# A change to a kernel

A Trainium2 kernel in Tile. Each change is traced through the code before it is run; then its result is given, and at the end why.

## The inputs

From the reference program:

~~~python
kernel_name = 'mk_adaln_attn_ffn_d2_seqx_r4_6bc801'
~~~

The reference program's inputs, by name, type and shape:

~~~text
x: float32 [2, 1024, 256]
itok_B_0_6: int32 [2]
itok_B_0_7: int32 [2]
itok_Sx32_0_1023: int32 [1024, 32]
condB_uprev: float32 [2]
itok_B_0_8: int32 [2]
mask_SxS_bk0: bool [1024, 1024]
mask_Sx32_bk1: bool [1024, 32]
L0_cond_down_w: float32 [8, 256, 128]
L0_cond_down_b: float32 [8, 128]
L0_cond_up_w: float32 [8, 128, 256]
L0_cond_up_b: float32 [8, 256]
L0_cond_ln_g: float32 [8, 256]
L0_cond_ln_b: float32 [8, 256]
L0_attn_key: float32 [4, 256, 256]
L0_attn_value: float32 [4, 256, 256]
L0_attn_time_maa_x: float32 [256]
L0_attn_time_maa_w: float32 [256]
L0_attn_time_maa_k: float32 [256]
L0_attn_time_maa_v: float32 [256]
L0_attn_time_maa_r: float32 [256]
L0_attn_time_maa_w1: float32 [256, 128]
L0_attn_time_maa_w2: float32 [4, 32, 256]
L0_attn_time_decay: float32 [256]
L0_attn_time_decay_w1: float32 [256, 64]
L0_attn_time_decay_w2: float32 [64, 256]
L0_attn_time_faaaa: float32 [4, 64]
L0_attn_W_r: float32 [256, 256]
L0_attn_W_k: float32 [256, 256]
L0_attn_W_v: float32 [256, 256]
L0_attn_W_o: float32 [256, 256]
L0_attn_ln_w: float32 [256]
L0_attn_ln_b: float32 [256]
L0_cond2_W1: float32 [256, 1024]
L0_cond2_b1: float32 [1024]
L0_cond2_W2: float32 [1024, 192]
L0_cond2_b2: float32 [192]
L0_cond2_We: float32 [8, 1024, 64]
L0_cond2_be: float32 [8, 64]
L0_ffn_Wg: float32 [256, 8]
L0_ffn_W1: float32 [8, 256, 1024]
L0_ffn_b1: float32 [8, 1024]
L0_ffn_W2: float32 [8, 1024, 256]
L0_ffn_b2: float32 [8, 256]
L1_cond_Wq: float32 [256, 256]
L1_cond_bq: float32 [256]
L1_cond_Wk: float32 [256, 256]
L1_cond_bk: float32 [256]
L1_cond_Wv: float32 [256, 256]
L1_cond_bv: float32 [256]
L1_cond_Wo: float32 [256, 256]
L1_cond_bo: float32 [256]
L1_attn_Wq: float32 [256, 16, 64]
L1_attn_Wk: float32 [256, 16, 64]
L1_attn_Wv: float32 [256, 16, 64]
L1_attn_Wo: float32 [16, 64, 256]
L1_cond2_W1: float32 [10, 256, 64]
L1_cond2_b1: float32 [10, 64]
L1_cond2_W2: float32 [10, 64, 256]
L1_cond2_b2: float32 [10, 256]
L1_cond2_gamma: float32 [10, 256]
L1_cond2_beta: float32 [10, 256]
L1_ffn_W_r: float32 [256, 256]
L1_ffn_W_k: float32 [256, 256]
L1_ffn_W_v: float32 [256, 256]
L1_ffn_mu_r: float32 [256]
L1_ffn_mu_k: float32 [256]
~~~

## The kernel

This version passes the check below. Parts that the changes do not touch are left out, as marked.

~~~python
from contextlib import ExitStack
import concourse.bass as bass
import concourse.tile as tile
from concourse import mybir
from concourse.ap import dram_disjoint_views
from concourse.masks import make_identity
from concourse._compat import with_exitstack
F32 = mybir.dt.float32
I32 = mybir.dt.int32
U8 = mybir.dt.uint8
AF = mybir.ActivationFunctionType
ALU = mybir.AluOpType
# ... lines 13 to 15 left out
P = 128
B = 2
S = 1024
T = B * S
C = 256
CK = 512
NCK = T // CK
NBLK = T // P
E = 8
CAP = 512
NSLOT = E * CAP
NEAR = 256
# ... lines 28 to 40 left out
    at, out = 0, {}
# ... lines 42 to 45 left out
WA, NWA = cols([("w1", 256), ("r", 512), ("k", 512), ("v", 512), ("o", 512), ("dw1", 256), ("w2", 256), ("dw2", 256)])
# ... lines 47 to 59 left out
        for j, step in enumerate(steps):
# ... lines 61 to 66 left out
def setup(k, ctx):
# ... lines 68 to 70 left out
    k.ident = cp.tile([P, P], F32, name="ident")
# ... lines 72 to 124 left out
def centre_weights(k, sp, pp, packed, table, n_wu, n_bu, mean=None, bank=dict(name="nv")):
# ... lines 126 to 137 left out
def inverse_root(k, sp, var, eps):
    std = sp.tile(list(var.shape), F32, name="nstd")
    k.nc.scalar.activation(std, var, AF.Sqrt, bias=k.eps[eps])
    rs = sp.tile(list(var.shape), F32, name="nrs")
    k.nc.vector.reciprocal(rs, std)
    return rs
def adapter_steps(k, sp, pp, x, ch, dst, tables, names, hid, direct=None):
# ... lines 145 to 153 left out
    def halves(t):
        if direct:
            return [t[:, c, :] for c in range(2)]
        both = sp.tile([P, CK], F32, name="both")
# ... lines 158 to 178 left out
    py = [pp.tile([P, CK], F32, name="ad", bufs=2) for c in range(2)]
    for c in range(2):
        hs = slice(0, hid) if hid == P else slice(c * hid, (c + 1) * hid)
        nc.tensor.matmul(py[c], lhsT=wu[hs, c * P : (c + 1) * P], rhs=z[hs], start=True, stop=True)
# ... lines 183 to 185 left out
    for cs in (slice(0, 1), slice(1, 2)) if direct else (slice(0, 2),):
# ... lines 187 to 199 left out
    rs = inverse_root(k, sp, pv, "ln")
# ... lines 201 to 220 left out
def tmix_in(k, x, r, kk, w, v):
# ... lines 222 to 224 left out
    W = {n: part(wa, WA, n, 2) for n in "rkv"}
# ... lines 226 to 232 left out
    ):
# ... lines 234 to 313 left out
        its = [dict(ch=ch) for ch in range(NCK)]
# ... lines 315 to 324 left out
def wkv(k, r, kk, w, v, y, x):
    nc, tc = k.nc, k.tc
    NC = S // P
    M = NC - 1
    H = P // 2
# ... lines 330 to 333 left out
    ):
# ... lines 335 to 342 left out
        def diagonal(pp, b, ru):
            for c in range(2):
                ps = [bank(pp, [P, NC, H]) for par in range(2)]
# ... lines 346 to 358 left out
        def level(pp, b, l):
            h = 1 << l
            ps = [bank(pp, [P, 2, NC, H // 2]) for par in range(2)]
# ... lines 362 to 387 left out
        def decay(sp, b, l):
# ... lines 389 to 392 left out
            rv = r[b].rearrange("p c (n two h) -> p (c n) two h", two=2, h=h)
            nc.gpsimd.tensor_mul(kv[:, :, 0, :], kv[:, :, 0, :], t2[:, :, 1].unsqueeze(2).to_broadcast([P, n, h]))
            nc.vector.tensor_mul(rv[:, :, 1, :], rv[:, :, 1, :], t2[:, :, 0].unsqueeze(2).to_broadcast([P, n, h]))
# ... lines 396 to 398 left out
        def last(pp, b):
            for c in range(2):
                ps = [bank(pp, [P, NC, H]) for par in range(2)]
                for ck in range(NC):
                    for par in range(2):
                        nc.tensor.matmul(
                            ps[par][halves[0], ck, :],
                            lhsT=kk[b][halves[par], c, ck * P : ck * P + H],
                            rhs=r[b][halves[par], c, ck * P + H : (ck + 1) * P],
                            start=True,
                            stop=True,
                        )
                for par, copy in enumerate((nc.scalar.copy, nc.vector.tensor_copy)):
                    copy(A[b][halves[0], par, c, :, H:P], ps[par][halves[0]])
            decay(ap, b, 6)
        def states(sp, b):
            kt = sp.tile([P, NC, C], F32, name="kt", bufs=1)
            for n in range(0, M, 2):
                e = min(n + 2, M)
                pk = qp.tile([P, 2, C], F32, name="pk")
                for ck in range(n, e):
                    for c in range(2):
                        nc.tensor.transpose(
                            pk[:, ck - n, c * P : (c + 1) * P], kk[b][:, c, ck * P : (ck + 1) * P], k.ident
                        )
                nc.scalar.copy(kt[:, n:e, :], pk[:, 0 : e - n, :])
            td = sp.tile([P, 2, H, M], F32, name="td")
            nc.gpsimd.memset(td, 0.0)
            nc.vector.tensor_copy(
                td[:, :, :, 1:M],
                tot[b].rearrange("p (c n) -> p c n", c=2)[:, :, 1:M].unsqueeze(2).to_broadcast([P, 2, H, M - 1]),
            )
            pd = sp.tile([P, 2, H, M], F32, name="pd", bufs=1)
            for c in range(2):
# ... lines 433 to 443 left out
                nc.scalar.copy(pd[:, c], pu[:, 0:M, :].rearrange("p n j -> p j n"))
# ... lines 445 to 448 left out
        def output(sp, b, st, n):
            py = [qp.tile([P, 2, 2, 2, H], F32, name=f"py{half}") for half in range(2)]
            for c in range(2):
                for i in range(2):
                    ck = n + i
                    for par in range(2):
                        o = c * P + par * H
                        for half, hs in enumerate(halves):
                            nc.tensor.matmul(
                                py[half][halves[par], c, i].rearrange("p a t -> p (a t)"),
# ... lines 459 to 464 left out
                    for own in range(2 if ck else 0):
                        for half, hs in enumerate(halves):
                            at = half if own == 0 else 1 - half
                            nc.tensor.matmul(
                                py[half][hs, c, i, own],
# ... lines 470 to 476 left out
            for a in range(2):
                t = sp.tile([P, 2, 2, H], F32, name="half")
                nc.scalar.copy(t, py[0][:, :, :, a])
                nc.vector.tensor_add(yv[:, :, :, a], t, py[1][:, :, :, 1 - a])
        with tiles(tc, name="wks", bufs=2) as sp, tiles(tc, name="wkp", bufs=1, space=PSUM) as pp:
# ... lines 482 to 490 left out
            for b in range(B):
                last(pp, b)
# ... lines 493 to 496 left out
        ):
# ... lines 498 to 500 left out
            for b in range(B):
                for n in range(0, NC, 2):
# ... lines 503 to 506 left out
                    if n % 4 == 2:
                        left.append(outs[(b * S + n * P) // CK])
# ... lines 509 to 511 left out
def tmix_out(k, sp, pp, y, x, ch):
# ... lines 513 to 523 left out
    rs = inverse_root(k, sp, pv, "gn")
    yield
    l = sp.tile([P, nb * 4, 64], F32, name="nl")
    nc.vector.tensor_copy(l, rs.unsqueeze(2).to_broadcast([P, nb * 4, 64]))
    yn = sp.tile([P, 2, CK], F32, name="yn", bufs=2)
    for c in range(2):
        pb = pp.tile([P, CK], F32, name="nb")
        for j in range(nb):
            at = (j * 2 + c) * 2
            nc.tensor.transpose(
                pb[:, j * P : (j + 1) * P], l[:, at : at + 2, :].rearrange("p g d -> p (g d)"), k.ident
# ... lines 535 to 545 left out
def cond2_0(k, x, o, choose, place):
# ... lines 547 to 551 left out
    ):
        end = len(C2CK) - 1
        for ch, (b0, nb) in enumerate(C2CK):
# ... lines 555 to 565 left out
            if 0 < ch < end:
                place(ch - 1)
            for c in range(2):
# ... lines 569 to 578 left out
                if ch == end and c == 0:
                    place(ch - 1)
            choose(ch)
        place(end)
def to_tokens(k, pp, src, blk, name):
    nc = k.nc
    pt = pp.tile([P, C], F32, name=name)
    for c in range(2):
        nc.tensor.transpose(pt[:, c * P : (c + 1) * P], src[:, c, blk * P : (blk + 1) * P], k.ident)
    return pt
class Route:
    def __init__(self, k, c2, xs, rp, rt, pp, qp):
        nc = k.nc
        self.k, self.c2, self.rp, self.rt, self.pp, self.qp = k, c2, rp, rt, pp, qp
        nb = CK // P
        self.rows = dram_disjoint_views(xs[:], 2 * NBLK)
# ... lines 595 to 599 left out
        self.at = rt.tile([P, NBLK, 2], F32, name="at")
# ... lines 601 to 606 left out
        nc.gpsimd.affine_select(
            out=tri, in_=tri, compare_op=ALU.is_ge, fill=0.0, base=0, pattern=[[1, P]], channel_multiplier=-1
# ... lines 609 to 624 left out
    def choose(self, ch):
# ... lines 626 to 640 left out
        for blk in range(b0, b0 + nb):
            nc.scalar.copy(self.ct[:, blk, 0:C], to_tokens(k, self.qp, self.c2, blk, "pt"))
        for kk in range(2):
# ... lines 644 to 649 left out
            nc.vector.tensor_tensor(cand, left, mx.unsqueeze(2).to_broadcast(N3), ALU.is_equal)
# ... lines 651 to 654 left out
            nc.vector.tensor_tensor(o, cand, first.unsqueeze(2).to_broadcast(N3), ALU.is_equal)
# ... lines 656 to 658 left out
    def place(self, ch):
# ... lines 660 to 668 left out
        for j, (j0, r) in enumerate(terms):
            n = nb - j0
            nc.tensor.matmul(
                cum[:, j0:], lhsT=k.ones, rhs=r.to_broadcast([P, n, 2, E]), start=False, stop=j == len(terms) - 1,
# ... lines 673 to 680 left out
        at, kept = self.at[:, bs], self.kept[:, bs]
        nc.vector.reduce_sum(kept, keep, axis=AX.X)
        nc.vector.reduce_sum(at, slot, axis=AX.X)
# ... lines 684 to 686 left out
        for kk in range(2):
            for blk in range(b0, b0 + nb):
                nc.gpsimd.indirect_dma_start(
                    out=self.rows[kk * NBLK + blk],
                    out_offset=bass.IndirectOffsetOnAxis(ap=self.si[:, blk, kk : kk + 1], axis=0),
# ... lines 692 to 699 left out
    def finish(self):
        k, rp, rt = self.k, self.rp, self.rt
# ... lines 702 to 707 left out
        k.more = rp.tile([P, E, CAP // P], F32, name="more")
        nc.vector.tensor_tensor(
            k.more,
            self.slot.unsqueeze(1).to_broadcast([P, E, CAP // P]),
            c1.unsqueeze(2).to_broadcast([P, E, CAP // P]),
            ALU.is_ge,
        )
        k.cw = rp.tile([P, 2, NBLK], F32, name="cw")
        def bc(t):
            return t.unsqueeze(2).to_broadcast(N3)
# ... lines 718 to 723 left out
        nc.scalar.activation(ex, ex, AF.Exp)
        den = tile2("den")
        nc.vector.reduce_sum(den, ex, axis=AX.X)
        rden = tile2("rden")
        nc.vector.reciprocal(rden, den)
# ... lines 729 to 740 left out
        nc.vector.reciprocal(rvs, vs)
        room = tile3("room")
        nc.vector.tensor_add(room, self.cum, c1.unsqueeze(1).to_broadcast(N3))
# ... lines 744 to 752 left out
def load_counts(k):
    nc, ins = k.nc, k.ins
    with tiles(k.tc, name="ldc", bufs=1, side="right") as lp:
        ii = lp.tile([P, 8, 32], I32, name="ii")
        nc.sync.dma_start(out=ii, in_=ins["idx"].rearrange("(q p) j -> p q j", p=P))
        mm = lp.tile([P, 8, 32], U8, name="mm")
# ... lines 759 to 783 left out
def moe(k, xs, ys, wp, loaded):
# ... lines 785 to 789 left out
    ):
        b2 = cp.tile([P, E * C], F32, name="b2")
        nc.sync.dma_start(out=b2, in_=ins["mb2"].to_broadcast([P, E * C]))
        rows = dram_disjoint_views(ys[:], E * 4)
# ... lines 794 to 797 left out
        for e in range(E):
# ... lines 799 to 811 left out
            no = xe[:, :, C]
            empty = sp.tile([P, 4], F32, name="empty")
            nc.vector.scalar_tensor_tensor(empty, no, 0.0, own[:, e], ALU.is_equal, ALU.mult)
            to = sp.tile([P, 4], F32, name="to")
            nc.vector.scalar_tensor_tensor(to, k.more[:, e], float(T), no, ALU.mult, ALU.add)
            row = sp.tile([P, 4], I32, name="row")
            nc.vector.scalar_tensor_tensor(row, to, -1.0, empty, ALU.add, ALU.add)
            xt = sp.tile([P, 2, CAP], F32, name="xt")
            for c in range(2):
                pt = pp.tile([P, CAP], F32, name="pt")
                for j in range(4):
                    nc.tensor.transpose(pt[:, j * P : (j + 1) * P], xe[:, j, c * P : (c + 1) * P], k.ident)
                nc.scalar.copy(xt[:, c, :], pt)
# ... lines 825 to 833 left out
            for j in range(4):
# ... lines 835 to 840 left out
                nc.gpsimd.indirect_dma_start(
                    out=rows[e * 4 + j],
                    out_offset=bass.IndirectOffsetOnAxis(ap=row[:, j : j + 1], axis=0),
# ... lines 844 to 846 left out
            if e + 2 < E:
                loaded.append(load_expert(k, wp, e + 2))
            count_keys(k, k.lc[:, e, :], e)
        log_counts(k, k.lc, *(sp.tile([P, 8, NEAR], F32, name="h") for _ in range(2)))
def combine(k, gp, x, ys):
    nc = k.nc
    gs = []
    for ch in range(NCK):
# ... lines 855 to 861 left out
        gs.append(g)
# ... lines 863 to 869 left out
    def add(ch, c, bank):
        ts = slice(ch * CK, (ch + 1) * CK)
        po = bank([P, CK])
        for j in range(4):
            nc.tensor.transpose(po[:, j * P : (j + 1) * P], gs[ch][0][:, j, c * P : (c + 1) * P], k.ident)
# ... lines 875 to 879 left out
def load_cond1(k, pool):
# ... lines 881 to 887 left out
    nc.vector.tensor_mul(
        k.bk.rearrange("p (m par) -> p m par", par=2),
        k.vec("bk", 0, 2).unsqueeze(2).to_broadcast([P, 2, 2]),
        k.vec("odd", 0, 2).unsqueeze(1).to_broadcast([P, 2, 2]),
# ... lines 892 to 894 left out
    nc.sync.dma_start(out=u, in_=ins["up"].to_broadcast([P, B]))
    lam = pool.tile([P, B], F32, name="lam")
    nc.scalar.activation(lam, u, AF.Exp, scale=-5.0)
    nc.vector.tensor_scalar_mul(lam, lam, 10.0)
    k.sel = pool.tile([P, B], F32, name="sel")
    nc.vector.tensor_scalar(k.sel, lam, 1.0, None, ALU.is_ge)
# ... lines 901 to 904 left out
def find_far(k, sp, bank):
# ... lines 906 to 908 left out
    nc.vector.tensor_scalar(far[:, 2:3], far[:, 2:3], float(NEAR), None, ALU.is_ge)
# ... lines 910 to 915 left out
def cond1_project(k, x, b, qT, kT, v, keys):
# ... lines 917 to 934 left out
    def keys_(bank, m, t0, n):
        pq = product(bank, wk, m, t0, n)
        for par in range(2):
            g = 2 * m + par
            nc.scalar.activation(
                kT[:, g, t0 : t0 + n], pq, AF.Identity, bias=k.bk[:, g : g + 1], scale=k.vec("odd", par)
            )
    def values(bank, j):
# ... lines 943 to 949 left out
        nc.scalar.copy(
# ... lines 951 to 954 left out
    for t0 in range(0, S, CK):
        for m in range(2):
            steps.append(lambda bank, m=m, t0=t0: queries(bank, m, t0))
            if keys > t0:
                steps.append(lambda bank, m=m, t0=t0: keys_(bank, m, t0, min(CK, keys - t0)))
    return steps + [lambda bank, j=j: values(bank, j) for j in range(0, keys // P, 2)]
def cond1_divide(k, sp, bank, aU, aT, qs):
    nc = k.nc
    a = sp.tile([P, 16, 16], F32, name="a")
    def divide():
        pa = bank([P, 4, P])
        for g in range(4):
            nc.tensor.transpose(pa[:, g, :], aU[g], k.ident)
        p4 = pa.rearrange("p g (r d) -> p (g r) d", d=32)
        rd = sp.tile([P, 16], F32, name="rd")
        nc.vector.reciprocal(rd, p4[:, :, 16])
        nc.vector.tensor_mul(a, p4[:, :, 0:16], rd.unsqueeze(2).to_broadcast([P, 16, 16]))
    def back():
        pb = bank([P, 4, P])
        a2 = a.rearrange("p h d -> p (h d)")
        for c in range(2):
            nc.tensor.transpose(pb[:, c, :], a2[:, c * P : (c + 1) * P], k.ident)
# ... lines 977 to 979 left out
def cond1_output(k, b, o, aT, bank, halves=(0, 1)):
    nc = k.nc
    wo = part(k.w1c, W1C, "o", 2)
    def step(half, c):
# ... lines 984 to 989 left out
    return [lambda half=half, c=c: step(half, c) for half in halves for c in range(2)]
def cond1_near(k, x, o, ys):
    nc, tc = k.nc, k.tc
    nkb = NEAR // P
    with tiles(tc, name="l1r", bufs=2) as rp, tiles(tc, name="mog", bufs=1) as gp:
        its, project = [], []
        sums = combine(k, gp, x, ys)
        for b in range(B):
            qT = rp.tile([P, 2, S], F32, name="qT")
            kT = rp.tile([P, 4, NEAR], F32, name="kT")
            v = rp.tile([P, nkb, 16, 32], F32, name="v")
            aT = rp.tile([P, 2, S], F32, name="aT")
            project.append(cond1_project(k, x, b, qT, kT, v, NEAR))
            its += [dict(at=(b, q0, g), qT=qT, kT=kT, v=v, aT=aT) for q0 in range(0, 8, 2) for g in range(4)]
        with tiles(tc, name="l1a", bufs=6, space=PSUM) as pp:
            for step in sums[0] + sums[1] + project[0] + [sums[2].pop(0), sums[3].pop(0)]:
                step(lambda shape: pp.tile(shape, F32, name="pb"))
# ... lines 1007 to 1009 left out
        ):
            def scores(it):
                b, q0, g = it["at"]
                it["ps"] = [pp.tile([P, 2, NEAR], F32, name=f"ps{i}") for i in range(4)]
                for j in range(2):
                    for i in range(4):
                        hp = slice(32 * i, 32 * i + 32)
                        nc.tensor.matmul(
                            it["ps"][i][:, j, :],
                            lhsT=it["qT"][hp, g // 2, (q0 + j) * P : (q0 + j + 1) * P],
                            rhs=it["kT"][hp, g, :],
# ... lines 1021 to 1024 left out
            def weights(it, half):
                b, q0, g = it["at"]
                for i in (2 * half, 2 * half + 1):
                    pe = sp.tile([P, 2, NEAR], F32, name="pe", bufs=10)
                    for j in range(2):
                        nm = sp.tile([P, 1], F32, name="nm", bufs=4)
                        nc.vector.tensor_tensor_reduce(
                            out=pe[:, j, :],
                            in0=it["ps"][i][:, j, :],
# ... lines 1034 to 1038 left out
                            accum_out=nm,
                        )
                        nc.scalar.activation(pe[:, j, :], pe[:, j, :], AF.Exp, bias=nm, scale=-1.0)
                    it["pe"].append(pe)
            def turn(it, half):
                ptps = []
                for i in (2 * half, 2 * half + 1):
                    ptp = pp.tile([P, nkb, 2, P], F32, name="ptp", bufs=2)
                    for j in range(2):
                        for kb in range(nkb):
                            nc.tensor.transpose(ptp[:, kb, j, :], it["pe"][i][:, j, kb * P : (kb + 1) * P], k.ident)
                    ptps.append(ptp)
                for copy, ptp in zip((nc.vector.tensor_copy, nc.scalar.copy), ptps):
                    pt = sp.tile([P, nkb, 2, P], F32, name="pt", bufs=8)
                    copy(pt, ptp)
                    it.setdefault("pt", []).append(pt)
            state = {}
            spare = ["pa"]
            def bank(shape):
                spare.append(spare.pop(0))
                return pp.tile(shape, F32, name=spare[-1])
            second = [lambda step=step: step(bank) for step in sums[2] + sums[3] + project[1]]
            later = second + [lambda: find_far(k, sp, bank)]
            def values(it):
# ... lines 1063 to 1069 left out
                for kb in range(nkb):
                    for i in range(4):
                        nc.tensor.matmul(
                            po[32 * i : 32 * i + 32],
                            lhsT=it["v"][:, kb, 4 * g + i, :],
                            rhs=it["pt"][i][:, kb],
# ... lines 1076 to 1078 left out
                nc.scalar.copy(aU[:, g], po)
# ... lines 1080 to 1086 left out
            for i in range(len(its) + 2):
                it, ahead = (its[j] if 0 <= j < len(its) else None for j in (i, i - 1))
# ... lines 1089 to 1095 left out
                if i >= 2:
                    values(its[i - 2])
# ... lines 1098 to 1102 left out
            spare += [f"ps{i}" for i in range(4)]
            if len(later) > 4:
                later[-5], later[-4] = later[-4], later[-5]
            for step in later:
                step()
def cond1_any(k, x, o, b):
    tc = k.tc
    with tiles(tc, name="l1r", bufs=1) as rp:
        qT = rp.tile([P, 2, S], F32, name="qT")
        kT = rp.tile([P, 4, S], F32, name="kT")
        v = rp.tile([P, 8, 16, 32], F32, name="v")
        aT = rp.tile([P, 2, S], F32, name="aT")
        with tiles(tc, name="l1a", bufs=8, space=PSUM) as pp:
            for step in cond1_project(k, x, b, qT, kT, v, S):
                step(lambda shape: pp.tile(shape, F32, name="pb"))
# ... lines 1118 to 1121 left out
        ):
            cond1_heads(k, b, qT, kT, v, aT, sp, pp, tp)
        with tiles(tc, name="l1o", bufs=4, space=PSUM) as pp:
            for step in cond1_output(k, b, o, aT, lambda shape: pp.tile(shape, F32, name="po")):
                step()
def cond1_heads(k, b, qT, kT, v, aT, sp, pp, tp):
    nc, ins = k.nc, k.ins
    state = {}
    def scores(it):
        qb, h0 = it["at"]
        if h0 == 0:
            mk8 = sp.tile([P, S], U8, name="mk8")
            nc.sync.dma_start(out=mk8, in_=ins["mask"][qb * P : (qb + 1) * P, :])
# ... lines 1135 to 1141 left out
        ps = [pp.tile([P, S], F32, name=f"ps{i}", bufs=1) for i in range(2)]
        for s0 in range(0, S, CK):
            for i in range(2):
                h = h0 + i
                hp = slice(32 * (h % 4), 32 * (h % 4) + 32)
                nc.tensor.matmul(
                    ps[i][:, s0 : s0 + CK],
                    lhsT=qT[hp, h // 8, qb * P : (qb + 1) * P],
                    rhs=kT[hp, h // 4, s0 : s0 + CK],
# ... lines 1151 to 1154 left out
        for i in range(2):
            pe = sp.tile([P, S], F32, name="pe", bufs=4)
            nm = sp.tile([P, 1], F32, name="nm")
            nc.vector.tensor_tensor_reduce(
                out=pe,
                in0=ps[i],
# ... lines 1161 to 1165 left out
                accum_out=nm,
            )
            nc.scalar.activation(pe, pe, AF.Exp, bias=nm, scale=-1.0)
            it["pe"].append(pe)
    def turn(it):
        it["pt"] = []
        for pe in it["pe"]:
            pt = sp.tile([P, 8, P], F32, name="pt", bufs=4)
            for half in range(2):
                ptp = pp.tile([P, 4, P], F32, name="ptp")
                for j in range(4):
                    o = (half * 4 + j) * P
                    nc.tensor.transpose(ptp[:, j, :], pe[:, o : o + P], k.ident)
                if half == 0:
                    nc.vector.tensor_copy(pt[:, 0:4], ptp)
                else:
                    nc.scalar.copy(pt[:, 4:8], ptp)
            it["pt"].append(pt)
    def values(it):
# ... lines 1185 to 1190 left out
        for kb in range(8):
            for i in range(2):
                h = h0 + i
                nc.tensor.matmul(
                    po[32 * (h % 4) : 32 * (h % 4) + 32],
                    lhsT=v[:, kb, h, :],
                    rhs=it["pt"][i][:, kb],
                    start=kb == 0,
                    stop=kb == 7,
                )
        if h0 % 4 == 2:
            nc.scalar.copy(aU[:, h0 // 4], po)
        if h0 == 14:
            bank = lambda shape: tp.tile(shape, F32, name="pa")
            for step in cond1_divide(k, sp, bank, [aU[:, g, :] for g in range(4)], aT, slice(qb * P, (qb + 1) * P)):
                step()
    staggered([dict(at=(qb, h)) for qb in range(8) for h in range(0, 16, 2)], scores, turn, values)
class Keys:
    def __init__(self, order):
# ... lines 1210 to 1217 stand in the diff
    def runs(self, n0, n1):
# ... lines 1219 to 1232 stand in the diff
        else:
            raise AssertionError((head, n, place))
        v = Ctx()
        v.head, v.place, v.start, v.used, v.blocks = head, place, start, used - start, blocks
        v.parts = [(0, size), (0, size)]
        other = blocks[blocks[0] == n]
        v.masked = self.at[other] - used
        v.kind = 0 if other > n else 1
        if len(near) == 3:
            rest = 2 * n - other
            v.merge = (self.at[other] - start, self.at[rest] - start)
            v.kind = 0 if rest > n else 1
            v.parts = [
                (0, size - P // 2 * (self.at[near[-1]] + P == start + size)),
                (P // 2 * (self.at[near[0]] == start), size),
# ... lines 1248 to 1254 stand in the diff
def load_attn1(k, pool, names):
    for n in names:
        k.w1a[n] = pool.tile([P, 2048], F32, name=f"w1a{n}")
        k.nc.sync.dma_start(out=k.w1a[n], in_=part(k.ins["w1a"], W1A, n))
def attn1(k, ci, x):
    nc, tc = k.nc, k.tc
    wk, wv = (k.w1a[n].rearrange("p (c n) -> p c n", c=2) for n in "kv")
# ... lines 1262 to 1279 stand in the diff
                gp = st.enter_context(tiles(tc, name="a1g", bufs=1))
                g = gp.tile([P, 2, 2, G], F32, name="g")
                sk = gp.tile([P, 8, G], F32, name="sk")
                for c in range(2):
                    nc.vector.reduce_sum(
                        g[:, c, 0, :], ci[:, c, b * S : (b + 1) * S].rearrange("p (g t) -> p g t", t=16), axis=AX.X
                    )
                nc.vector.tensor_copy(g[:, :, 1, :], g[:, :, 0, :])
                pp = st.enter_context(tiles(tc, name="a1a", bufs=2 if b else 3, space=PSUM))
                beside = []
                if b:
                    dp = st.enter_context(tiles(tc, name="a1d", bufs=1))
# ... lines 1292 to 1294 left out
                for m in range(8):
                    ms = slice(m * P, (m + 1) * P)
                    for half in range(2):
# ... lines 1298 to 1301 left out
                        gs = slice(half * G // 2, (half + 1) * G // 2)
                        nc.vector.reduce_sum(sk[:, m, gs], pq.rearrange("p (g t) -> p g t", t=16), axis=AX.X)
                        for i in range(2):
                            hp = slice(64 * i, 64 * i + 64)
                            for n0, n1 in KEYS[i].runs(4 * half, 4 * half + 4):
                                at, w = KEYS[i].at[n0], (n1 - n0) * P
                                o = (n0 - 4 * half) * P
                                copy = nc.vector.tensor_copy if i else nc.scalar.copy
                                copy(kT[hp, m, at : at + w], pq[hp, o : o + w])
                    if beside:
                        next(beside[m // 4])
                    if m % 4 == 3:
                        for i in range(2):
                            hp = slice(64 * i, 64 * i + 64)
                            for at in KEYS[i].sums:
                                nc.gpsimd.tensor_copy(kT[hp, m - 3 : m + 1, at : at + G], sk[hp, m - 3 : m + 1])
                for half in range(2):
                    hs = slice(half * CK, (half + 1) * CK)
                    for j in range(NB):
# ... lines 1321 to 1326 left out
                        if j % 2:
                            nc.scalar.copy(v[:, j, hs], pv)
# ... lines 1329 to 1335 left out
                    for i in range(2):
                        for j in range(2):
                            rows = slice((i ^ j) * G, ((i ^ j) + 1) * G)
                            nc.vector.tensor_copy(
                                sv[rows, j, 4 * half : 4 * half + 4],
                                pv[rows].rearrange("p (m i d) -> p m i d", i=2, d=64)[:, :, i],
                            )
            with (
                tiles(tc, name="a1s", bufs=2) as sp,
                tiles(tc, name="a1p", bufs=2, space=PSUM) as pp,
                tiles(tc, name="a1y", bufs=1, space=PSUM) as yp,
            ):
                attn1_heads(k, b, x, ci, kT, v, sv, (wbs, near), rp, sp, pp, yp)
def attn1_heads(k, b, x, ci, kT, v, sv, masks, rp, sp, pp, yp):
    nc = k.nc
    wbs, near = masks
    wq = k.w1a["q"].rearrange("p (c n) -> p c n", c=2)
    wo = k.w1a["o"].rearrange("p (c n) -> p c n", c=8)
# ... lines 1354 to 1362 stand in the diff
            pq = pp.tile([P, 4, 2 * P], F32, name="ps")
            for i in range(4):
                for c in range(2):
                    nc.tensor.matmul(
                        pq[:, i, :],
                        lhsT=wq[:, c, (m + i) * P : (m + i + 1) * P],
                        rhs=ci[:, c, b * S + n * P : b * S + (n + 2) * P],
                        start=c == 0,
                        stop=c == 1,
                    )
            nc.scalar.activation(qT, pq, AF.Copy, scale=0.125)
    def scores(it):
        n, m = it["at"]
        if n == m == 0:
            queries(0)
        if m == 4 and n % 2 == 1 and n + 1 < NB:
            queries(n + 1)
# ... lines 1380 to 1386 stand in the diff
            pe = sp.tile([P, 2, W], F32, name="pe", bufs=4)
            for half in range(2):
                qs = slice((n % 2) * P + half * 64, (n % 2) * P + half * 64 + 64)
                for hp, view in zip(hps, views):
                    c0, c1 = view.parts[half]
                    nc.tensor.matmul(
                        ps[hps[half], view.head, c0:c1],
                        lhsT=rows["qT", n // 2, m // 4][hp, (m + pair) % 4, qs],
                        rhs=kT[hp, m + pair, view.start + c0 : view.start + c1],
# ... lines 1396 to 1412 stand in the diff
                    out=pe[:, j],
                    in0=ps[:, i, view.used : view.used + W],
                    in1=wbs[:, o : o + W],
                    scale=-1.0,
                    scalar=0.0,
                    op0=ALU.add,
                    op1=ALU.min,
                    accum_out=nm[:, col],
                )
                nc.scalar.activation(
# ... lines 1423 to 1435 stand in the diff
        pts = yp.tile([P, 2, 2, P], F32, name="pts")
        for pair in range(2):
# ... lines 1438 to 1459 stand in the diff
        views = window(n)
        for pair in range(2):
            for view in views:
                hs = slice(64 * view.place, 64 * view.place + 64)
                nc.tensor.matmul(
                    py[64 * view.head : 64 * view.head + 64, (m + pair) % 4, :],
                    lhsT=sv[hs, views[0].place, m + pair, :],
                    rhs=it["pts"][hs, 0, pair, :],
                    start=pair == 0,
                    stop=False,
                    skip_group_check=True,
                )
    def values(it):
        n, m = it["at"]
        k0 = max(0, n - 1)
        keys = [v[:, n], v[:, n - 1], v[:, n + 1]] if inner(n) else [v[:, k0], v[:, k0 + 1]]
        for pair in range(2):
            for j in range(len(keys)):
                for i in range(2):
                    hs = slice((2 * (m + pair) + i) * 64, (2 * (m + pair) + i) * 64 + 64)
                    nc.tensor.matmul(
                        py[64 * i : 64 * i + 64, (m + pair) % 4, :],
                        lhsT=keys[j][:, hs],
                        rhs=it["pt"][:, j, 2 * pair + i, :],
                        start=False,
                        stop=j == len(keys) - 1,
                        skip_group_check=True,
                    )
# ... lines 1488 to 1494 stand in the diff
        yT = rows["yT"]
        ts = slice(b * S + (n - 1) * P, b * S + (n + 1) * P)
        po = pp.tile([P, 2, CK], F32, name="ps")
        for c in range(2):
            for m in range(8):
                nc.tensor.matmul(
# ... lines 1501 to 1511 stand in the diff
def ffn1(k, x, q, out):
    nc, tc = k.nc, k.tc
    wr, wk, wv = (part(k.wf, WF, n, 2) for n in "rkv")
    with (
        tiles(tc, name="f1s", bufs=2) as sp,
        tiles(tc, name="adp", bufs=1, space=PSUM) as ap,
        tiles(tc, name="f1p", bufs=5, space=PSUM) as pp,
    ):
        def ffn(ch):
            cur = q[:, :, ch * CK : (ch + 1) * CK]
            at = 1 if ch % 2 == 0 else 0
            prev = q[:, :, ch * CK + at - 1 : (ch + 1) * CK - 1]
# ... lines 1524 to 1559 left out
            for j in range(0, 4, 2):
                px = pp.tile([P, 2, C], F32, name="f")
                for jj in range(2):
                    t0 = (ch * 4 + j + jj) * P
                    for c in range(2):
                        nc.tensor.transpose(px[:, jj, c * P : (c + 1) * P], x[:, c, t0 : t0 + P], k.ident)
# ... lines 1566 to 1577 left out
def program(ctx: ExitStack, tc: tile.TileContext, ins, out):
# ... lines 1579 to 1593 left out
    with tiles(tc, name="w0", bufs=1) as wp:
# ... lines 1595 to 1598 left out
        k.d0.append(load_adapter0(k, wp, 1))
        for ch in range(2, NCK):
            load_x(nc.sync, ch)
        with tiles(tc, name="rkwv", bufs=1) as ap:
            r, kk, w = ([ap.tile([P, 2, S], F32, name=f"{n}{b}") for b in range(B)] for n in "rkw")
            v = ap.tile([P, NBLK, C], F32, name="v")
            with tiles(tc, name="zero", bufs=1) as zp:
# ... lines 1606 to 1609 left out
                for t, n in ((xs, 2 * NSLOT), (ys, 2 * T)):
                    f = t.shape[-1]
                    for i in range(n // 1024):
                        nc.sync.dma_start(
                            out=t[i * 1024 : (i + 1) * 1024, :].rearrange("(p j) f -> p j f", p=P),
                            in_=z[:, 0:f].unsqueeze(1).to_broadcast([P, 8, f]),
# ... lines 1616 to 1618 left out
            with tiles(tc, name="y0", bufs=1) as yp:
                y = yp.tile([P, 2, T], F32, name="y")
                wkv(k, r, kk, w, v, y, x)
    k.w1a = {}
    with tiles(tc, name="c", bufs=1) as cp, tiles(tc, name="w3k", bufs=1, side="right") as kp:
        c2 = cp.tile([P, 2, T], F32, name="c2")
        k.far = cp.tile([1, B + 1], I32, name="isfar")
        with tiles(tc, name="cnt", bufs=1) as np_:
            with tiles(tc, name="mor", bufs=1, side="right") as rp:
                with tiles(tc, name="mow", bufs=2, side="right") as ep:
                    with tiles(tc, name="mort", bufs=1, side="right") as rt:
# ... lines 1630 to 1632 left out
                        ):
# ... lines 1634 to 1636 left out
                            route = Route(k, c2, xs, rp, rt, pp, pp)
                            cond2_0(k, x, c2, route.choose, route.place)
# ... lines 1639 to 1648 left out
        with tc.If(far == 0) as near:
            rest()
        with near.Else():
# ... lines 1652 to 1659 left out
def layout(inputs):
    import numpy as np
    a = {n: np.asarray(v) for n, v in inputs.items()}
# ... lines 1663 to 1674 left out
    vecs = dict(
# ... lines 1676 to 1682 left out
    wa = dict(
# ... lines 1684 to 1687 left out
    w1c = dict(
# ... lines 1689 to 1693 left out
    wf = dict(r=pm(a["L1_ffn_W_r"].T), k=pm(a["L1_ffn_W_k"].T), v=pm(a["L1_ffn_W_v"].T), g=pm(a["L0_ffn_Wg"]))
    d0 = [
        dict(
# ... lines 1697 to 1701 left out
    d2 = [
        dict(
# ... lines 1704 to 1713 left out
    for h in 1 << np.arange(6):
        t = np.arange(64).reshape(-1, 2, h)[:, 1].reshape(1, -1)
        lvl.append(((s // h) % 2 == 0) & (t // h == s // h + 1))
    lvl = np.stack(lvl, 1)
    out = dict(
# ... lines 1719 to 1729 left out
        mask=a["mask_SxS_bk0"], up=a["condB_uprev"][None, :],
    )
    return {n: np.ascontiguousarray(v) for n, v in out.items()}
def kernel(**inputs):
# ... lines 1734 to 1736 left out
    arrays = {f"in_{n}": v for n, v in layout(inputs).items()}
    ins = {
        n[3:]: nc.dram_tensor(n, v.shape, mybir.dt.from_np(v.dtype), kind="ExternalInput").ap()
        for n, v in arrays.items()
    }
    out = nc.dram_tensor("out_x", (T, C), F32, kind="ExternalOutput").ap()
# ... lines 1743 to 1746 left out
~~~

## The check

Each version is built for the chip and then run in the instruction-level simulator with its race detector on. The run must end, and the outputs must be finite and agree with the reference within bounds. A version can fail by a data race, a semaphore race, a deadlock, NaN or inf, wrong values, a read of memory that it has not written, or a refusal by the build. The simulator fills memory that was never written with NaN and refuses most reads of bytes that still belong to an earlier tile. Tile gives a tile its slot at its first write; tiles of one tag take their slots in the order in which the code first writes them, while other ready work may be reordered; a deadlock over slots is found when the kernel is built.

## Change 1, to the kernel above

~~~diff
--- before.py
+++ after.py
@@ -1210,8 +1210,8 @@
         self.at, self.sums, at = {}, [], 0
         for n in order:
             if n is None:
-                self.sums.append(at)
-                at += S // 16
+                self.sums.append(at + 1)
+                at += S // 16 + 2
             else:
                 self.at[n] = at
                 at += P
@@ -1219,14 +1219,15 @@
         cuts = [n for n in range(n0 + 1, n1) if self.at[n] != self.at[n - 1] + P]
         return list(zip([n0, *cuts], [*cuts, n1]))
     def view(self, head, n, place):
-        G, W = S // 16, 2 * P + S // 16
+        G = S // 16
+        W = 2 * P + 1 + G
         near = [j for j in (n - 1, n, n + 1) if j in self.at]
-        size = len(near) * P + G
         for s in self.sums:
             start = min(s, self.at[near[0]])
-            if max(s + G, self.at[near[-1]] + P) - start != size:
+            size = max(s + G, self.at[near[-1]] + P) - start
+            if size - len(near) * P - G > 2:
                 continue
-            used = s - 2 * P if place == 0 else s
+            used = s - 1 - 2 * P if place == 0 else s
             blocks = [j for j in near if used <= self.at[j] and self.at[j] + P <= used + W]
             if start <= used and used + W <= start + size and n in blocks and len(blocks) == 2:
                 break
@@ -1248,7 +1249,7 @@
             ]
         return v
 KEYS = [Keys([0, 1, None, 2, 3, None, 4, 5, None, 6, 7]), Keys([None, 0, 1, 2, None, 3, 4, None, 5, 6, 7, None])]
-MASKS_AT = (512, 192, 832)
+MASKS_AT = (514, 193, 835)
 def window(n):
     first = 0 if n == 0 or n in (1, 3, 5) else 1
     return [KEYS[i].view(i, n, first ^ i) for i in range(2)]
@@ -1262,18 +1263,21 @@
     NB = S // P
     G = S // 16
     with tiles(tc, name="a1r", bufs=1) as rp:
-        wbs = rp.tile([P, MASKS_AT[2] + P + 3 * G], F32, name="wbs")
+        wbs = rp.tile([P, MASKS_AT[2] + P + 3 * G + 1], F32, name="wbs")
         nc.gpsimd.memset(wbs, 0.0)
         masks = [wbs[:, a : a + P] for a in MASKS_AT]
         for t, op, sign in zip(masks, (ALU.not_equal, ALU.is_gt, ALU.is_gt), (1, -1, 1)):
             nc.gpsimd.affine_select(
                 out=t, in_=t, compare_op=op, fill=-1.0e9, base=0, pattern=[[sign, P]], channel_multiplier=-sign
             )
-        near = rp.tile([P, 2, P], U8, name="near")
-        for i in range(2):
-            nc.vector.tensor_scalar(near[:, i], masks[1 + i], 0.0, None, ALU.is_ge)
+        near = rp.tile([P, 3, P], U8, name="near")
+        for i in range(3):
+            nc.vector.tensor_scalar(near[:, i], masks[1 + i % 2], 0.0, None, ALU.is_ge)
         for b in range(B):
-            kT = rp.tile([P, 8, S + 4 * G], F32, name="kT")
+            kT = rp.tile([P, 8, S + 4 * (G + 2)], F32, name="kT")
+            for i in range(2):
+                for at in KEYS[i].sums:
+                    nc.gpsimd.memset(kT[64 * i : 64 * i + 64, :, at - 1 : at + G + 1 : G + 1], 0.0)
             v = rp.tile([P, NB, 1024], F32, name="v")
             sv = rp.tile([P, 2, 8, 64], F32, name="sv")
             with ExitStack() as st:
@@ -1354,9 +1358,12 @@
     NB = S // P
     G = S // 16
     rows = {}
-    W = 2 * P + G
+    W = 2 * P + 1 + G
     def inner(n):
         return 0 < n < NB - 1
+    def blocks(ps, at):
+        v = ps[:, 0, at[0] : at[0] + P]
+        return bass.AP(v.tensor, v.offset, [v.ap[0], [CK + at[1] - at[0], 2], v.ap[1]])
     def queries(n):
         for m in range(0, 8, 4):
             qT = rows["qT", n // 2, m // 4] = rp.tile([P, 4, 2 * P], F32, name="qT", bufs=3)
@@ -1380,7 +1387,7 @@
         views = window(n)
         hps = [slice(64 * i, 64 * i + 64) for i in range(2)]
         it["pe"] = []
-        den = sp.tile([P, 4], F32, name="den")
+        den = sp.tile([P, 4], F32, name="den", bufs=3)
         nm = sp.tile([P, 4], F32, name="nm")
         for pair in range(2):
             ps = pp.tile([P, 2, CK], F32, name="ps")
@@ -1396,17 +1403,16 @@
                         start=True,
                         stop=True,
                     )
+            if inner(n):
+                kinds = [v.kind for v in views]
+                mask = near[:, kinds[0] : kinds[0] + 2] if kinds[0] != kinds[1] else near[:, kinds[0] : kinds[0] + 1]
+                nc.vector.copy_predicated(
+                    blocks(ps, [v.merge[0] for v in views]),
+                    mask.to_broadcast([P, 2, P]) if kinds[0] == kinds[1] else mask,
+                    blocks(ps, [v.merge[1] for v in views]),
+                )
             for view in views:
                 i, j = view.head, view.place
-                if inner(n):
-                    to, of = view.merge
-                    both, one = (slice(0, 64), slice(64, P)) if view.kind == 0 else (slice(64, P), slice(0, 64))
-                    for rs, cs in ((slice(0, P), both), (one, one)):
-                        nc.vector.copy_predicated(
-                            ps[rs, i, to + cs.start : to + cs.stop],
-                            near[rs, view.kind, cs],
-                            ps[rs, i, of + cs.start : of + cs.stop],
-                        )
                 o = MASKS_AT[0 if inner(n) else 1 + view.kind] - view.masked
                 col = slice(2 * pair + i, 2 * pair + i + 1)
                 nc.vector.tensor_tensor_reduce(
@@ -1423,13 +1429,17 @@
                     pe[:, j], pe[:, j], AF.Exp, bias=nm[:, col], scale=-1.0, accum_out=den[:, col]
                 )
             it["pe"].append(pe)
-        extra = sp.tile([P, 4], F32, name="extra")
-        nc.scalar.activation(extra, nm, AF.Exp)
-        rd = sp.tile([P, 4], F32, name="rd")
-        nc.vector.tensor_add(rd, den, extra)
-        nc.vector.reciprocal(rd, rd)
-        it["rd"] = sp.tile([P, 4, 64], F32, name="rdw")
-        nc.scalar.copy(it["rd"], rd.unsqueeze(2).to_broadcast([P, 4, 64]))
+        it["den"] = den
+    def recip(pts, it):
+        if it["no"]:
+            rdw = items[it["no"] - 1]["rdw"]
+            for pair in range(2):
+                nc.tensor.transpose(pts[:, 1, pair, :], rdw[:, 2 * pair : 2 * pair + 2].rearrange("p i d -> p (i d)"), k.ident)
+        if it["no"] < len(items):
+            rd = sp.tile([P, 4], F32, name="rd")
+            nc.vector.reciprocal(rd, it["den"])
+            it["rdw"] = sp.tile([P, 4, 64], F32, name="rdw")
+            nc.scalar.copy(it["rdw"], rd.unsqueeze(2).to_broadcast([P, 4, 64]))
     def turn(it):
         n, m = it["at"]
         pt = [yp.tile([P, 4, P], F32, name=f"pt{j}") for j in range(2)]
@@ -1438,22 +1448,31 @@
             pe = it["pe"][pair].rearrange("p i w -> p (i w)")
             for view in window(n):
                 for j, block in enumerate(view.blocks):
-                    at = view.place * 3 * P + j * P
+                    at = view.place * (3 * P + 2) + j * P
                     to = pt[block != n] if inner(n) else pt[block != max(0, n - 1)]
                     nc.tensor.transpose(to[:, 2 * pair + view.head, :], pe[:, at : at + P], k.ident)
-            nc.tensor.transpose(pts[:, 0, pair, :], pe[:, 2 * P : 3 * P], k.ident)
-        for pair in range(2):
-            rd = it["rd"][:, 2 * pair : 2 * pair + 2].rearrange("p i d -> p (i d)")
-            nc.tensor.transpose(pts[:, 1, pair, :], rd, k.ident)
+            nc.tensor.transpose(pts[:, 0, pair, :], pe[:, 2 * P + 1 : 3 * P + 1], k.ident)
+        recip(pts, it)
         ptt = it["pt"] = sp.tile([P, 3, 4, P], F32, name="ptt")
         its = it["pts"] = sp.tile([P, 2, 2, P], F32, name="ptts")
         nc.scalar.copy(ptt[:, 0], pt[0])
         if inner(n):
-            for i in range(2):
-                nc.vector.tensor_mul(ptt[:, 1 + i], pt[1], near[:, i : i + 1, :].to_broadcast([P, 4, P]))
+            nc.vector.tensor_mul(
+                ptt[:, 1:3],
+                pt[1].unsqueeze(1).to_broadcast([P, 2, 4, P]),
+                near[:, 0:2].unsqueeze(2).to_broadcast([P, 2, 4, P]),
+            )
         else:
             nc.vector.tensor_copy(ptt[:, 1], pt[1])
-        nc.scalar.copy(its, pts)
+        if it["no"]:
+            nc.scalar.copy(its, pts)
+        else:
+            nc.scalar.copy(its[:, 0], pts[:, 0])
+    def last():
+        pts = yp.tile([P, 2, 2, P], F32, name="pts")
+        recip(pts, dict(no=len(items)))
+        items[-1]["last"] = sp.tile([P, 2, 2, P], F32, name="ptts")
+        nc.scalar.copy(items[-1]["last"][:, 1], pts[:, 1])
     py = yp.tile([P, 4, P], F32, name="py")
     def sums(it):
         n, m = it["at"]
@@ -1488,7 +1507,8 @@
         if n % 2 == 0 and m == 0:
             rows["yT"] = rp.tile([P, 8, 2 * P], F32, name="yT")
         ns = slice((n % 2) * P, (n % 2 + 1) * P)
-        nc.vector.tensor_mul(rows["yT"][:, m : m + 2, ns], py[:, m % 4 : m % 4 + 2], it["pts"][:, 1])
+        after = it["last"] if it is items[-1] else items[it["no"] + 1]["pts"]
+        nc.vector.tensor_mul(rows["yT"][:, m : m + 2, ns], py[:, m % 4 : m % 4 + 2], after[:, 1])
         if m == 6 and n % 2 == 1:
             output(n)
     def output(n):
@@ -1501,11 +1521,13 @@
                     po[:, c, 0 : 2 * P], lhsT=wo[:, m, c * P : (c + 1) * P], rhs=yT[:, m, :], start=m == 0, stop=m == 7
                 )
         nc.vector.tensor_add(x[:, :, ts], x[:, :, ts], po[:, :, 0 : 2 * P])
-    items = [dict(at=(n, m)) for n in range(NB) for m in range(0, 8, 2)]
+    items = [dict(at=(n, m), no=4 * n + m // 2) for n in range(NB) for m in range(0, 8, 2)]
     for i in range(len(items) + 2):
         for j, step in ((0, scores), (2, sums), (1, turn), (2, values)):
             if 0 <= i - j < len(items):
                 step(items[i - j])
+            elif j == 1 and i:
+                last()
 def adapter2_steps(k, sp, pp, x, ch, q):
     ts = slice(ch * CK, (ch + 1) * CK)
     return adapter_steps(k, sp, pp, x, ch, q[:, :, ts], (k.d2, D2), ("w1", "w2", "b1", "b2"), 64)
~~~

### Trace

1. The hunks, in order.
- `Keys.__init__`: each sums slot grows from 64 to 66 columns, data at `at + 1`.
- `view`: `W` = 321, `size` per candidate, `used = s - 1 - 2 * P` for place 0.
- `MASKS_AT` becomes (514, 193, 835); `wbs` is 1156 wide; `near` gets 3 planes.
- `kT` is 1288 wide; a gpsimd memset writes the two pad columns per slot.
- `blocks` builds an AP over both banks of `ps`; `den` gets `bufs=3`.
- One `copy_predicated` replaces four.
- `extra` is removed; `recip` computes `rd` and `rdw` in `turn`, transposes the previous item's `rdw`.
- `turn`: new `pe` offsets, one `tensor_mul`, partial copy for item 0; `last()` uses tags `pts`, `ptts`.
- `values` reads `after[:, 1]`; the driver calls `last()`.

2. Key layout. KEYS[0]: blocks 0,128; sums 257; blocks 322,450; sums 579; blocks 644,772; sums 901; blocks 966,1094, end 1222. KEYS[1]: sums 1; blocks 66,194,322; sums 451; blocks 516,644; sums 773; blocks 838,966,1094; sums 1223, end 1288. `kT` is 1024+264 = 1288, enough. The memset slice `at - 1 : at + G + 1 : G + 1` names `at-1` and `at+64`, both pads, on the head's own 64 partitions, once per `b`.

3. Views.
- n=0: head 0 place 0: s=257, start 0, size 321, used 0, blocks [0,1], pad 256. Head 1 place 1: s=1, start 1, size 321, used 1, range 1..322, pad 65, blocks at 66, 194.
- n=1: head 0: size 450, excess 2, used 0, blocks [0,1], masked 0, merge (0,322), kind 0, parts (0,386),(64,450). Head 1: s=1, size 449, merge (65,321), masked 65, kind 0, parts (0,385),(0,449).
- n=2 (first=1): head 0 place 1: s=257, start 128, size 450, relative used 129, blocks [2,3], masked 193, merge (322,0), kind 1. Head 1 place 0: s=1 gives size 643, skipped; s=451, start 194, size 450, blocks [1,2], merge (0,322), kind 0.
- n=3: head 0 start 322, merge (0,322), kind 0. Head 1 place 1: s=451, start 322, size 450, blocks [3,4], merge (322,0), kind 1.
- n=6: head 0 merge (322,0), kind 1. Head 1 place 0: s=1223, used 966, start 838, size 449, merge (128,0), kind 1.
- n=7: head 0 s=901, size 321, place 1; head 1 s=1223, start 966, size 321.
Every view holds exactly one zero pad column, and sizes stay within 512 columns of a bank.

4. The pad stands in for `extra`. Its score is 0 plus the `wbs` value, and exp(0·-1 + nm) joins `den` through `accum_out`. Is `wbs` zero there? Inner: o = 514 − masked, masked in {0,128,65,193}: ranges span 321 to 835, clear of mask 1 (193..321) and mask 2 (835..963). The pad lies outside the `other` block, hence outside 514..642. n=0: kind 0, masked 128 or 193, o = 65 or 0, top 386 < 514. n=7: kind 1, masked 65 or 0, o = 770 or 835, top 1156 = the tile width, bottom above 642. All clear.

5. `pe` offsets. Flattened width 642. Place 0: blocks 0,128, pad 256, sums 257..321. Place 1: sums 321..385, pad 385, blocks 386 = 3P+2 and 514..642. `pe[:, 2*P+1 : 3*P+1]` = 257..385 holds both sums. These agree.

6. `near` planes are masks 1, 2, 1. Kinds (0,1) take planes 0:2, giving 0,1; kinds (1,0) take 1:3, giving 1,0. Equal kinds broadcast one plane. Right per head. The step `CK + at[1] - at[0]` stays inside the partition's row of 1024: n=2 gives 322 and 322+190 = 512, that is head 1 column 0. The operand spans two banks, and both data and output sit in PSUM as one input plus the output; the mask is in SBUF.

7. What the merged copy reads. The old loop covered the `both` columns on all rows and the `one` columns on `one` rows, skipping one 64×64 corner. The new call covers all 128 rows by 128 columns of both the `to` and `of` blocks. The matmuls write only `ps[hps[half], view.head, c0:c1]` from `view.parts[half]`. Run n=1, head 0: half 0 (rows 0..63) writes columns 0..386; half 1 (rows 64..127) writes 64..450. The source block is 322..450. Rows 0..63, columns 386..450 are not written in this `ps` tile. That is exactly the skipped corner: kind 0, `one` = 64..128, source 322+64 = 386. Head 1 likewise: rows 0..63, columns 385..449. The new `copy_predicated` names these bytes in its source pattern.

8. Who owns those bytes? Tag `ps` has 2 slots. Before n=1: `queries(0)` takes one `pq` tile of [P,4,256], filling both banks on all partitions, then eight n=0 tiles write columns 0..321. The first n=1 tile is the tenth of the tag, so the other slot than `pq`. The corner holds either an earlier tile's bytes (from this tag or an earlier pool on those banks) or nothing written. The predicate is zero over that corner: mask 1 keeps key index below query index, and keys 64..127 exceed rows 0..63. So the values would be right on the chip, but the read covers the whole access pattern and the simulator refuses most reads of bytes belonging to an earlier tile. This first happens at item (n=1, m=0), pair 0.

9. Does the `rows 64..127, columns 0..64` hole matter too? It lies in the destination block of head 0; there the predicate is all ones and the copy fills it, as the old `both` pass did. Not a new read.

10. `recip` timing. Order per i: scores(i), sums(i−2), turn(i−1), values(i−2). turn(k) transposes `rdw` of k−1, written in turn(k−1), and values(k−1) runs in the same trip after turn(k), reading `items[k]["pts"][:, 1]`. `den` lives from scores(k) to turn(k) one trip later: two live, three slots. `rdw`: the read of k−1 precedes the write of k, one live. `ptts` (pool `bufs=2`): its(k) is read by values(k−1) and sums(k); its(k+1) is written after sums(k), one live. Item 0 never has plane 1 read.

11. The driver's `elif j == 1 and i`: i−1 out of range at i=0 (blocked by `and i`) and i = 33 only, since range runs to 33 and i=32 gives 31. At i=33: sums(31), `last()`, values(31). `last` is set before its read; `dict(no=32)` skips the `den` branch.

12. The fused `tensor_mul` has one PSUM input with three free dims, one with step 0; `near[:, 0:2]` gives the same planes. PSUM `ps` keeps its shape; SBUF growth is small.

13. Weighing. Offsets, masks, pads and the delayed reciprocal close. The one fault is step 7: the merged `copy_predicated` reads a 64×64 corner of `ps` that this tile's matmuls leave unwritten, on every schedule, at n=1. A refusal of the hand-built AP is possible but not shown. The forecast is a refused read of stale or unwritten PSUM.

Verdict before the run: it reads memory that it has not written, or goes out of bounds (chance of passing: 10 in 100).

### Result

The version read memory that it had not written, or went out of bounds.

~~~text
RuntimeError: Attempt to read data for psum tensor ps_8018 (id: 781) accessed memory that's potentially conflicting with
  - ps_7810 (line 1370, id: 762)
~~~

## Trying a fix

Step 7 found it. The read tile is `ps_8018`; `ps_7810`, line 1370, is a `pq` of `queries`. Step 8 miscounts: `queries` takes two `pq`, one per slot. The matmuls must write the corner; trimming the copy would split it again.

~~~diff
--- before.py
+++ after.py
@@ -1244,8 +1244,4 @@
             v.merge = (self.at[other] - start, self.at[rest] - start)
             v.kind = 0 if rest > n else 1
-            v.parts = [
-                (0, size - P // 2 * (self.at[near[-1]] + P == start + size)),
-                (P // 2 * (self.at[near[0]] == start), size),
-            ]
         return v
 KEYS = [Keys([0, 1, None, 2, 3, None, 4, 5, None, 6, 7]), Keys([None, 0, 1, 2, None, 3, 4, None, 5, 6, 7, None])]
~~~

Both halves now keep `(0, size)`, so each inner `ps` tile is written on all 128 rows over every column that the merged copy names. The sizes, 449 or 450, fit a bank, and all those `kT` columns are written. The predicate discards the added source corner, so values stay. The remaining risk is the hand-built AP: its gap between runs stays unwritten, and a bounds test over its whole span would still refuse it. That seems less likely than an exact test. Chance of passing: 82 in 100.

The patched version passed the check.

The run confirms that the wider matmuls end the refusal, though the patched version was not run on a chip. The patch cures the fault, since the read bytes are now written. It gives up the trimmed matmuls: half 0 of n=1, head 0, writes 450 columns instead of 386. By step 9 the trim on the destination side needed no removal, though no run tests that alone. The try's "its gap between runs stays unwritten" is too wide: in that gap only columns 450 to 511 of the first bank stay unwritten, and the matmuls write the rest. The pass shows that the check does not refuse the operand for those 62 columns.

## Why change 1 failed

The deciding rule is the check's own: a predicated copy's source read of bytes that still belong to an earlier tile is refused, whatever the predicate then selects. The passing kernel has the same holes in `parts`, but its `((slice(0, P), both), (one, one))` loop skipped that corner.

By the code only the checker objects: `near` is zero over the corner (for kind 0, mask 1 needs partition greater than column), so no stale value is selected.

The trace in hindsight. The forecast was right, and step 7 decided it with the correct corner. Step 3 is false in "merge (128,0)" for n=6, head 1: 1094 − 838 gives (256,0). Its "exactly one zero pad column" holds for the `W` columns that a view uses, not for a whole view of size 450, which spans two pads. Step 8 is false beyond its count of `pq` tiles: "tenth of the tag, so the other slot than `pq`" should be the eleventh, and `pq` tiles had filled both slots, which fixes the owner that step 8 left open. Step 6 took the two-bank hand-built operand as legal and step 13 left its refusal open; the build accepted it, and the patched version keeps it and passes. No second fault showed.

To carry over. When several partial copies from a PSUM tile are merged into one wider predicated copy, compare the full source pattern, partition by column, with what has been written to that tile by then. A zero predicate does not exempt those bytes from the simulator's ownership check.
